# A change to a kernel

A Trainium2 kernel in raw Bass. Each change is traced through the code before it is run; then its result is given, and at the end why.

## The inputs

From the reference program:

~~~python
kernel_name = 'mk_flamingo_gated_d2_seqx_r8_7550d1'
~~~

The reference program's inputs, by name, type and shape:

~~~text
x: float32 [32, 100, 256]
ctx_512: float32 [32, 1444, 64]
g_xattn: float32 [2]
g_ffn: float32 [2]
L0_xattn_Wq: float32 [256, 256]
L0_xattn_Wkv_expand: float32 [512, 64]
L0_xattn_Wout: float32 [256, 256]
L0_ffn_router_w: float32 [8, 256]
L0_ffn_w_gate: float32 [8, 176, 256]
L0_ffn_w_up: float32 [8, 176, 256]
L0_ffn_w_down: float32 [8, 256, 176]
L1_xattn_Wq: float32 [2048, 256]
L1_xattn_w_kc_q: float32 [16, 128, 192]
L1_xattn_w_kc_kv: float32 [16, 128, 64]
L1_xattn_W_qr: float32 [16, 192, 64]
L1_xattn_W_kr: float32 [16, 64, 64]
L1_xattn_Wo: float32 [256, 2048]
L1_ffn_w1: float32 [1024, 256]
L1_ffn_b1: float32 [1024]
L1_ffn_gamma: float32 [1024]
L1_ffn_beta: float32 [1024]
L1_ffn_w2: float32 [256, 1024]
L1_ffn_b2: float32 [256]
~~~

## The kernel

This version passes the check below. Parts that the changes do not touch are left out, as marked.

~~~python
from contextlib import ExitStack
import concourse.bass as bass
from concourse import mybir
F32 = mybir.dt.float32
F32R = mybir.dt.float32r
BF16 = mybir.dt.bfloat16
U32 = mybir.dt.uint32
ALU = mybir.AluOpType
ACT = mybir.ActivationFunctionType
AX = mybir.AxisListType
B, S, D = 32, 100, 256
LK, DL = 1444, 64
G = 4
NG = B // G
T = G * S
# ... lines 16 to 18 left out
E, I = 8, 176
RAW = E * I * KT
IT = E * I // 128
HK, CQ, R = 128, 192, 64
HALF = CQ // 2
NT = 12
KP = 121
# ... lines 26 to 30 left out
PRIMED = 1
# ... lines 32 to 43 left out
def phase_load(nc, ctx, sem, io, m):
    loaded, gates = sem("inputs_loaded"), sem("gates_ready")
    with nc.Block() as block:
        @block.sync
        def _(sp):
            sp.dma_start(m.ident[:], io["ident"]).then_inc(loaded, 16)
            sp.dma_start(m.gates[:, 0:2], io["g_xattn"].partition_broadcast(128)).then_inc(loaded, 16)
            sp.dma_start(m.gates[:, 2:4], io["g_ffn"].partition_broadcast(128)).then_inc(loaded, 16)
            sp.wait_ge(loaded, 16 * 3)
        @block.scalar
        def _(a):
            a.wait_ge(loaded, 16 * 3)
            a.activation(m.tg[:], m.gates[:], ACT.Tanh).then_inc(gates, 1)
        @block.vector
        def _(v):
            v.memset(m.mhalf[:], -0.5).then_inc(gates, 1)
            v.wait_ge(loaded, 16 * 3)
            v.tensor_copy(m.identr[:], m.ident[:]).then_inc(gates, 1)
def phase_l0_attention(nc, outer, sem, io, m):
    NQ = 4
    counters = []
    with ExitStack() as ctx:
        sb = lambda n, s, d=F32: ctx.enter_context(nc.sbuf_tensor(n, s, d))
        ps = lambda n, s, d=F32: ctx.enter_context(nc.psum_tensor(n, s, d))
        def count(name):
            counters.append(sem(name))
            return counters[-1]
        wq_raw, wo, wk_raw, wv_raw = m.cvo[:, 0:KT, :], m.cvo[:, KT:2 * KT, :], m.cvo[0:DL, 2 * KT, :], m.cvo[0:DL, 2 * KT + 1, :]
        wq = [sb(f"a_wq{i}", [128, KT, D], F32R) for i in range(2)]
        wk = [sb(f"a_wk{i}", [DL, D], F32R) for i in range(2)]
        wv = [sb(f"a_wv{i}", [DL, D], F32R) for i in range(2)]
        lat = sb("a_lat", [S, B * DL])
# ... lines 76 to 79 left out
        latg = sb("a_latg", [S, G + 1, DL])
        stats, mv, ve, rstd = sb("a_stats", [S, G, 6]), sb("a_mv", [S, G, 2]), sb("a_ve", [S, G]), sb("a_rstd", [S, G])
        xn = sb("a_xn", [S, G, D])
        xt = [sb(f"a_xt{i}", [128, KT, T], F32R) for i in range(2)]
        latt = [sb(f"a_latt{i}", [DL, T], F32R) for i in range(2)]
        qt = sb("a_qt", [128, KT, T])
        kt = sb("a_kt", [128, KT, T])
# ... lines 87 to 99 left out
        w_loaded, w_ready = sem("a_w_loaded"), count("a_w_ready")
        x_first, x_rest, moe_split = sem("a_x_first"), sem("a_x_rest"), count("a_moe_split")
# ... lines 102 to 107 left out
        f_ready, x_added = count("a_f_ready"), count("a_x_added")
# ... lines 109 to 112 left out
        with nc.Block() as block:
            @block.sync
            def _(sp):
                for c in counters:
                    sp.sem_inc(c, PRIMED)
                sp.dma_start(wq_raw, io["L0_WqT"].rearrange("(k p) n -> p k n", p=128)).then_inc(w_loaded, 16)
                sp.dma_start(wk_raw, io["L0_WkvT"][:, 0:D]).then_inc(w_loaded, 16)
                sp.dma_start(wv_raw, io["L0_WkvT"][:, D:2 * D]).then_inc(w_loaded, 16)
                sp.dma_start(wo, io["L0_WoutT"].rearrange("(k p) n -> p k n", p=128)).then_inc(w_loaded, 16)
                sp.dma_start(lat[:].rearrange("s (b d) -> s b d", b=B),
                             io["ctx_512"][:, 0:S, :].rearrange("b s d -> s b d")).then_inc(w_loaded, 16)
                sp.dma_start(mask_raw[:], io["causal"]).then_inc(w_loaded, 16)
                sp.dma_start(headsel_raw[:], io["headsel"]).then_inc(w_loaded, 16)
# ... lines 126 to 128 left out
                for i, n in enumerate(("L0_gateT", "L0_upT", "L0_downT")):
                    w = io[n].rearrange("(k p) n -> p k n", p=128)
                    sp.dma_start(m.moe_raw[i].rearrange("p (k n) -> p k n", k=w.shape[1]), w).then_inc(m.moe_loaded, 16)
                sp.wait_ge(w_loaded, 16 * NLOAD)
                sp.wait_ge(x_first, 16)
                sp.wait_ge(x_rest, 16 * 3)
                sp.wait_ge(m.moe_loaded, 16 * 3)
            @block.gpsimd
            def _(g):
                g.wait_ge(w_loaded, 16 * NLOAD)
                with g.Fori(0, NG) as it:
                    g.wait_ge(dense_mm, PRIMED + it * ND)
                    g.tensor_copy(latg[:, 0:G, :].rearrange("s j d -> s (j d)"), lat[:, bass.ds(it * G * DL, G * DL)]).then_inc(latg_ready, 1)
# ... lines 142 to 144 left out
            def _(v):
                v.wait_ge(w_loaded, 16 * NLOAD)
                for raw, w in ((wq_raw, wq), (wk_raw, wk), (wv_raw, wv)):
                    v.tensor_copy(w[0][:], raw).then_inc(w_ready, 1)
                v.wait_ge(w_ready, PRIMED + 3)
                for raw, w in ((wq_raw, wq), (wk_raw, wk), (wv_raw, wv)):
                    v.tensor_tensor(w[1][:], raw, w[0][:].bitcast(F32), ALU.subtract).then_inc(w_ready, 1)
                v.tensor_copy(mask[:], mask_raw[:].unsqueeze(1).broadcast_to((S, 4, S))).then_inc(w_ready, 1)
                v.memset(va[:, :, :, HD], 1.0).then_inc(w_ready, 1)
                v.memset(latg[:, G, :], 0.0).then_inc(w_ready, 1)
                v.tensor_copy(identb[:], m.ident[:]).then_inc(w_ready, 1)
                v.tensor_copy(headsel[:], headsel_raw[:].unsqueeze(2).broadcast_to((128, 8, S))).then_inc(w_ready, 1)
                v.wait_ge(w_ready, PRIMED + NW)
# ... lines 158 to 166 left out
                def evacuate(it, n):
                    v.wait_ge(dense_mm, PRIMED + it * ND + n + 1)
                    src = s_ps[:, n % 4, 0:T]
                    if n < 3:
                        hi, lo = (xt[0][:, n, :], xt[1][:, n, :]) if n < 2 else (latt[0][:], latt[1][:])
                        src = src if n < 2 else s_ps[0:DL, 2, 0:T]
# ... lines 173 to 192 left out
                def group(it, more):
# ... lines 194 to 212 left out
                    def add_x(b):
                        v.wait_ge(f_ready, PRIMED + it * G + b + 1)
                        v.scalar_tensor_tensor(xg(b), f_ps[0:S, 0:D], m.tg[0:S, 0:1], xg(b), ALU.mult, ALU.add).then_inc(x_added, 1)
# ... lines 216 to 243 left out
                    v.wait_ge(x_added, PRIMED + (it + 1) * G)
                def split_moe():
                    v.wait_ge(m.moe_loaded, 16 * 3)
# ... lines 247 to 259 left out
                with v.Fori(0, NG - 1) as it:
                    group(it, True)
                group(NG - 1, False)
            @block.scalar
            def _(a):
                with a.Fori(0, NG) as it:
# ... lines 266 to 289 left out
            def _(pe):
                pe.wait_ge(w_ready, PRIMED + NW)
                parts = ((0, 0), (0, 1), (1, 0))
                def dense(it, n):
# ... lines 294 to 297 left out
                    o = s_ps[:, n % 4, 0:T]
# ... lines 299 to 324 left out
                def group(it, more):
# ... lines 326 to 335 left out
                    def turn_out(b):
                        nb = it * G + b
                        pe.wait_ge(cn_ready, PRIMED + nb + 1)
                        pe.wait_ge(x_added, PRIMED + nb)
# ... lines 340 to 386 left out
                for k in range(ND):
                    dense(0, k)
                with pe.Fori(0, NG - 1) as it:
                    group(it, True)
                group(NG - 1, False)
def phase_moe(nc, outer, sem, io, m):
    counters = []
    with ExitStack() as ctx:
        sb = lambda n, s, d=F32: ctx.enter_context(nc.sbuf_tensor(n, s, d))
        ps = lambda n, s, d=F32: ctx.enter_context(nc.psum_tensor(n, s, d))
        def count(name):
            counters.append(sem(name))
            return counters[-1]
        RING = 4
        wg, wu = m.wg, m.wu
        wd = [sb(f"b_wd{i}", [128, IT, D], F32R) for i in range(2)]
        wd_raw = m.moe_raw[2].rearrange("p (t n) -> p t n", t=IT)
# ... lines 404 to 410 stand in the diff
        xt = [sb(f"b_xt{i}", [128, KT, T], F32R) for i in range(2)]
        rmax, rdiff, rexp, rsum, rinv = (sb("b_rmax", [S, G]), sb("b_rdiff", [S, G, E]), sb("b_rexp", [S, G, E]),
                                         sb("b_rsum", [S, G]), sb("b_rinv", [S, G]))
# ... lines 414 to 420 stand in the diff
        act_hi, act_lo = sb("b_act_hi", [128, RING, T], F32R), sb("b_act_lo", [128, RING, T], F32R)
        gu_ps = ps("b_gu_ps", [128, 2, 3, 512])
        y_ps = ps("b_y_ps", [128, 2, 512])
        w_loaded, w_ready = sem("b_w_loaded"), count("b_w_ready")
        ln, rstd_ready, xn_ready = count("b_ln"), count("b_rstd_ready"), count("b_xn_ready")
        xt_ps_ready, split_hi, xt_ready = count("b_xt_ps_ready"), count("b_split_hi"), count("b_xt_ready")
        logits_ready, router, rexp_ready = count("b_logits_ready"), count("b_router"), count("b_rexp_ready")
# ... lines 428 to 433 stand in the diff
        NW = 4
        NR = 11 + 4 * G
        LN_AT = 4
        with nc.Block() as block:
            @block.sync
            def _(sp):
                for c in counters:
                    sp.sem_inc(c, PRIMED)
                sp.dma_start(wr_raw[:], io["L0_routerT"].rearrange("(k p) n -> p k n", p=128)).then_inc(w_loaded, 16)
                sp.dma_start(expert_raw.rearrange("p t n -> p (t n)"), io["expert_rows"]).then_inc(w_loaded, 16)
                sp.dma_start(iota8[:], io["iota8"].partition_broadcast(S)).then_inc(w_loaded, 16)
                sp.wait_ge(w_loaded, 16 * 3)
# ... lines 446 to 451 stand in the diff
                    g.wait_ge(ln, PRIMED + (it + 1) * (2 * G + 1))
                    g.tensor_tensor(rstd[:], ve[:], m.mhalf[0:S, 0:G], ALU.pow).then_inc(rstd_ready, 1)
                def group(it, more):
                    for t in range(IT):
                        g.wait_ge(hi_ready, PRIMED + it * IT + t + 1)
                        g.tensor_tensor(act_lo[:, t % RING, :], act[:, t % RING, :], act_hi[:, t % RING, :].bitcast(F32),
# ... lines 458 to 463 stand in the diff
                with g.Fori(0, NG - 1) as it:
                    group(it, True)
                group(NG - 1, False)
            @block.vector
            def _(v):
                def normalise_rows(it):
                    xg = lambda j: m.x[:, bass.ds((it * G + j) * D, D)]
                    layernorm_stats(v, xg, stats, mv, ve, G, ln, it * (2 * G + 1), m.carrier)
                    v.wait_ge(rstd_ready, PRIMED + it + 1)
                    for j in range(G):
                        v.tensor_scalar(xn[:, j, :], xg(j), mv[:, j, 0:1], rstd[:, j:j + 1],
                                        ALU.subtract, ALU.mult).then_inc(xn_ready, 1)
                def split_rows(it):
                    for k in range(KT):
                        v.wait_ge(xt_ps_ready, PRIMED + it * KT + k + 1)
                        v.tensor_copy(xt[0][:, k, :], gu_ps[:, 1, k, 0:T]).then_inc(split_hi, 1)
                        v.wait_ge(split_hi, PRIMED + it * KT + k + 1)
                        v.tensor_tensor(xt[1][:, k, :], gu_ps[:, 1, k, 0:T], xt[0][:, k, :].bitcast(F32),
                                        ALU.subtract).then_inc(xt_ready, 1)
                def group(it, more):
                    def gate(t):
                        i = it * IT + t
                        v.wait_ge(silu_ready, PRIMED + i + 1)
                        v.wait_ge(up_ready, PRIMED + i + 1)
                        v.tensor_tensor(gated[:, t % RING, :], silu[:, t % 2, :], gu_ps[:, t % 2, 1, 0:T], ALU.mult).then_inc(gated_ready, 1)
                    def weigh(t):
                        i = it * IT + t
# ... lines 491 to 494 left out
                        v.tensor_tensor(act[:, t % RING, :], gated[:, t % RING, :], gu_ps[:, t % 2, 2, 0:T], ALU.mult).then_inc(act_ready, 1)
# ... lines 496 to 540 left out
                    cps = gu_ps[0:E, 0, 2, 0:T]
                    v.tensor_copy(combt[0:E, :], cps).then_inc(combt_hi, 1)
                    v.wait_ge(combt_hi, PRIMED + it + 1)
                    v.tensor_tensor(combt[32:32 + E, :], cps, combt[0:E, :].bitcast(F32), ALU.subtract).then_inc(combt_ready, 1)
                    gate(3)
                    weigh(0)
                    weigh(1)
                    for t in range(4, IT):
                        gate(t)
                        weigh(t - 2)
                        if t == LN_AT + 2 and more:
                            normalise_rows(it + 1)
                    weigh(IT - 2)
                    if more:
                        split_rows(it + 1)
                    weigh(IT - 1)
                    v.wait_ge(down_done, PRIMED + (it + 1) * IT)
                    for h in range(2):
                        xs = m.x[:, bass.ds((it * G + 2 * h) * D, 2 * D)]
                        v.scalar_tensor_tensor(xs, y_ps[0:S, h, :], m.tg[0:S, 2:3], xs, ALU.mult, ALU.add).then_inc(x_added, 1)
                    v.wait_ge(x_added, PRIMED + (it + 1) * 2)
                normalise_rows(0)
                v.wait_ge(w_loaded, 16 * 3)
# ... lines 564 to 570 stand in the diff
                with v.Fori(0, NG - 1) as it:
                    group(it, True)
                group(NG - 1, False)
            @block.scalar
            def _(a):
                def group(it):
                    def swish(t):
                        i = it * IT + t
                        a.wait_ge(gate_ready, PRIMED + i + 1)
                        if t >= 2:
                            a.wait_ge(gated_ready, PRIMED + i - 1)
                        a.activation(silu[:, t % 2, :], gu_ps[:, t % 2, 0, 0:T], ACT.Silu).then_inc(silu_ready, 1)
                    def high(t):
                        i = it * IT + t
                        a.wait_ge(act_ready, PRIMED + i + 1)
                        if t >= RING:
                            a.wait_ge(down_done, PRIMED + i - RING + 1)
# ... lines 588 to 594 left out
                    for t in range(4, IT):
                        swish(t)
                        high(t - 2)
                    high(IT - 2)
                    high(IT - 1)
                a.activation(wd[0][:], wd_raw, ACT.Copy).then_inc(wd_hi_ready, 1)
                with a.Fori(0, NG) as it:
                    group(it)
            @block.tensor
            def _(pe):
                parts = ((0, 0), (0, 1), (1, 0))
                def turn_rows(it):
                    pe.wait_ge(xn_ready, PRIMED + (it + 1) * G)
                    for k in range(KT):
                        for j in range(G):
                            mm = pe.transpose(gu_ps[:, 1, k, j * S:(j + 1) * S], xn[:, j, k * 128:(k + 1) * 128], m.ident[0:S, 0:S])
                        mm.then_inc(xt_ps_ready, 1)
# ... lines 612 to 619 left out
                def group(it, more):
                    def rows_of(t):
                        n = it * IT + t
                        if t >= 2:
                            pe.wait_ge(gated_ready, PRIMED + n - 1)
                        for j, (w, done) in enumerate(((wg, gate_ready), (wu, up_ready))):
                            for i, (wi, x) in enumerate(parts):
                                for k in range(KT):
                                    mm = pe.matmul(gu_ps[:, t % 2, j, 0:T], w[wi][:, k, t * 128:(t + 1) * 128], xt[x][:, k, :],
                                                   start=(i == 0 and k == 0), stop=(i == 2 and k == KT - 1))
                            mm.then_inc(done, 1)
                    def spread(t):
                        if t >= 2:
                            pe.wait_ge(act_ready, PRIMED + it * IT + t - 1)
                        pe.matmul(gu_ps[:, t % 2, 2, 0:T], expert[:, t, :], combt[:], start=True, stop=True).then_inc(spread_ready, 1)
                    def down(t):
                        n = it * IT + t
                        pe.wait_ge(lo_ready, PRIMED + n + 1)
                        if t == 0:
                            pe.wait_ge(x_added, PRIMED + it * 2)
                        for b in range(G):
                            for i, (w, rows) in enumerate(((0, act_hi), (1, act_hi), (0, act_lo))):
                                mm = pe.matmul(y_ps[0:S, b // 2, (b % 2) * D:(b % 2 + 1) * D], rows[:, t % RING, b * S:(b + 1) * S], wd[w][:, t, :],
                                               start=(t == 0 and b % 2 == 0 and i == 0), stop=(t == IT - 1 and i == 2), skip_group_check=True)
# ... lines 644 to 647 left out
                    pe.wait_ge(act_ready, PRIMED + it * IT)
# ... lines 649 to 654 left out
                    for t in range(4, IT):
# ... lines 656 to 658 left out
                    spread(IT - 2)
                    if more:
                        pe.wait_ge(gated_ready, PRIMED + it * IT + IT - 1)
                        turn_rows(it + 1)
                    spread(IT - 1)
                    for t in range(IT - 4, IT):
                        if t == IT - 1 and more:
                            route(it + 1)
                        down(t)
                turn_rows(0)
                pe.wait_ge(w_ready, PRIMED + NW)
                route(0)
                pe.wait_ge(wd_lo_ready, PRIMED + 1)
                with pe.Fori(0, NG - 1) as it:
                    group(it, True)
                group(NG - 1, False)
def phase_l1_weights(nc, outer, sem, io, m):
    with ExitStack() as ctx:
        sb = lambda n, s, d=F32: ctx.enter_context(nc.sbuf_tensor(n, s, d))
        ps = lambda n, s, d=F32: ctx.enter_context(nc.psum_tensor(n, s, d))
# ... lines 679 to 685 stand in the diff
        m_mm, m_out, c_mm, c_out = sem("w_m_mm"), sem("w_m_out"), sem("w_c_mm"), sem("w_c_out")
# ... lines 687 to 699 stand in the diff
                for h in range(H):
                    if h >= 4:
                        pe.wait_ge(a_out, h - 3)
                    for k in range(KT):
                        mm = pe.matmul(a_ps[:, h % 4, k * CQ:(k + 1) * CQ], wq[:, h, k * 128:(k + 1) * 128], kcq[:, h, :], start=True, stop=True)
                    mm.then_inc(a_mm, 1)
                pe.wait_ge(loaded, 16 * 4)
                for h in range(H):
                    if h >= 2:
                        pe.wait_ge(m_out, h - 1)
                    for i in range(2):
                        mm = pe.matmul(b_ps[0:HALF, h % 2, i * DL:(i + 1) * DL], qr[:, h, i * HALF:(i + 1) * HALF], kr[:, h, :], start=True, stop=True)
                    mm.then_inc(m_mm, 1)
                for hh in range(H // 2):
                    if hh >= 2:
                        pe.wait_ge(c_out, hh - 1)
                    for c in range(2):
                        h = 2 * (4 * c + hh % 4) + hh // 4
                        mm = pe.matmul(b_ps[c * DL:(c + 1) * DL, 2 + hh % 2, 0:D], kckv[:, h, :], wo[:, h, :], start=True, stop=True)
# ... lines 719 to 728 left out
            def _(a):
                for h in range(H):
                    a.wait_ge(m_mm, h + 1)
                    src = b_ps[0:HALF, h % 2, 0:2 * DL].rearrange("p (i d) -> p i d", i=2)
# ... lines 733 to 736 left out
def phase_l1_attention(nc, outer, sem, io, m):
# ... lines 738 to 744 left out
    with ExitStack() as ctx:
        counters = []
        sb = lambda n, s, d=F32: ctx.enter_context(nc.sbuf_tensor(n, s, d))
        ps = lambda n, s, d=F32: ctx.enter_context(nc.psum_tensor(n, s, d))
        def count(name):
            counters.append(sem(name))
            return counters[-1]
        qcos, qsin = sb("c_qcos", [HALF, 2, S]), sb("c_qsin", [HALF, 2, S])
        kcos, ksin = sb("c_kcos", [KP, NT, DL]), sb("c_ksin", [KP, NT, DL])
        stats, mv, ve, rstd = sb("c_stats", [S, G, 6]), sb("c_mv", [S, G, 2]), sb("c_ve", [S, G]), sb("c_rstd", [S, G])
        xa, xr = sb("c_xa", [S, G, D]), sb("c_xr", [S, G, D])
        xt = [sb(f"c_xt{i}", [128, KT, T], F32R) for i in range(2)]
        rc, rs, rot = sb("c_rc", [HALF, 2, T]), sb("c_rs", [HALF, 2, T]), sb("c_rot", [HALF, 4, 2, T])
        q1 = sb("c_q1", [128, G, CH * CQS], F32R)
        q2 = sb("c_q2", [65, G, CH * CQS], F32R)
        kv, kva = sb("c_kv", [KP, NT, DL]), sb("c_kva", [KP, NT, DL])
        val, ones = sb("c_val", [KP, 2, NT, DL]), sb("c_ones", [KP, 32])
        k1 = [sb(f"c_k1{i}", [128, NT * KP], F32R) for i in range(2)]
        k2 = [sb(f"c_k2{i}", [65, NT * KP], F32R) for i in range(2)]
# ... lines 764 to 771 left out
        t_loaded, consts = sem("c_t_loaded"), count("c_consts")
        xa_loaded, xr_loaded, x_stored = sem("c_xa_loaded"), [sem(f"c_xr_loaded{j}") for j in range(G)], sem("c_x_stored")
# ... lines 774 to 777 left out
        kv_loaded, kv_roped, kva_ready = sem("c_kv_loaded"), count("c_kv_roped"), count("c_kva_ready")
        v_ready = count("c_v_ready")
        kt_ready, k1_hi, k1_ready, k2_ready = count("c_kt_ready"), count("c_k1_hi"), count("c_k1_ready"), count("c_k2_ready")
        maxs_ready, mneg_ready, row_loaded = count("c_maxs_ready"), count("c_mneg_ready"), [sem(f"c_row_loaded{i}") for i in range(CH)]
# ... lines 782 to 784 left out
        den_loaded, rdb_row, rdb_loaded = sem("c_den_loaded"), sem("c_rdb_row"), sem("c_rdb_loaded")
        f_ready, x_added = count("c_f_ready"), count("c_x_added")
# ... lines 787 to 821 left out
        with nc.Block() as block:
            @block.sync
            def _(sp):
                for c in counters:
                    sp.sem_inc(c, PRIMED)
                def load_rows(g):
                    sp.dma_start(xa[:], io["spill"][bass.ds(g * G, G)].rearrange("b s d -> s b d")).then_inc(xa_loaded, 16)
                def load_residual(b, j):
                    sp.dma_start(xr[:, j, :], io["spill"][bass.ds(b, 1)].rearrange("b s d -> (b s) d")).then_inc(xr_loaded[j], 16)
# ... lines 831 to 836 left out
                def spread_denominators(ch):
# ... lines 838 to 844 left out
                    for i in range(2):
                        sp.dma_start(rdb[i * DL:(i + 1) * DL, :], io["den"][i * HALFQ:(i + 1) * HALFQ].partition_broadcast(DL)).then_inc(rdb_loaded, 16)
                def load_row(ch, j, c, t0, t1):
                    for t in range(t0, t1):
                        sp.wait_ge(mneg_ready, PRIMED + ch * NQT + t + 1)
                        sp.sem_inc(m.carrier, 1)
                        sp.dma_start(q2[DL:DL + 1, j, c * CQS + t * 128:c * CQS + t * 128 + QT[t]].bitcast(F32), mneg[0:QT[t], c, t:t + 1].bitcast(F32)).then_inc(row_loaded[c], 16)
                def store_rows(b, j, more):
                    sp.wait_ge(x_added, PRIMED + b + 1)
                    sp.sem_inc(m.carrier, 1)
                    sp.dma_start(io["spill"][bass.ds(b, 1)].rearrange("b s d -> (b s) d"), xr[:, j, :]).then_inc(x_stored, 16)
# ... lines 856 to 898 left out
                with sp.Fori(0, NG - 1) as it:
                    group(it, True)
                    head(it + 1, True)
                group(NG - 1, False)
                spread_denominators(B * CH - 1)
                store_rows(B - 1, G - 1, False)
                for c in range(CH):
                    sp.wait_ge(row_loaded[c], B * NQT * 16)
                sp.wait_ge(kv_loaded, B * 48)
                sp.wait_ge(t_loaded, 16 * 4)
                sp.wait_ge(xa_loaded, 16 * NG)
                for j in range(G):
                    sp.wait_ge(xr_loaded[j], 16 * NG)
                sp.sem_inc(m.carrier, 1)
                sp.wait_ge(x_stored, 16 * B)
                sp.sem_inc(m.carrier, 1)
            @block.gpsimd
            def _(g):
# ... lines 917 to 919 left out
                def rotate_keys(b, a):
# ... lines 921 to 929 left out
                    if a == 2:
                        g.wait_ge(kv_roped, PRIMED + 2 * b + 2)
                        for i in range(2):
                            c0 = slice(i * DL // 2, (i + 1) * DL // 2)
                            c1 = slice((1 - i) * DL // 2, (2 - i) * DL // 2)
# ... lines 935 to 939 left out
                def copy_keys(b, j):
                    g.wait_ge(k1_hi, PRIMED + (b + 1) * 3)
                    g.sem_inc(m.carrier, 1)
                    g.tensor_copy(k2[j % 2][0:DL, :], k1[j % 2][0:DL, :]).then_inc(k2_ready, 1)
# ... lines 944 to 953 left out
                def add_pair(it, u, j, c, q):
                    k = keys_of(2 * q)
                    g.wait_ge(exp_ready, PRIMED + 4 * (it * NP + u + 1))
                    g.wait_ge(acc_ready, PRIMED + ACC * ((it * G + j) * CH + c) + max(q - 2, 1) * (q > 1))
                    g.sem_inc(m.carrier, 1)
                    g.tensor_tensor(psum[0:k, u % 2, :], p[0:k, 2 * u % 4, :], p[0:k, (2 * u + 1) % 4, :], ALU.add).then_inc(psum_ready, 1)
                def group(it, more):
                    for u, j, c, q in pairs():
                        b, at = it * G + j, c * CP + q
                        add_pair(it, u, j, c, q)
                        if more or j + 1 < G:
                            if at < 3:
                                rotate_keys(b + 1, at)
                            if at == 4:
                                g.wait_ge(pv_done, PRIMED + b * CT)
                                place_values(b + 1, (j + 1) % 2)
                        if at == 5 and j + 1 < G:
# ... lines 971 to 976 stand in the diff
                    rotate_keys(0, i)
                place_values(0, 0)
                head(0)
                with g.Fori(0, NG - 1) as it:
                    group(it, True)
                    head(it + 1)
                group(NG - 1, False)
            @block.vector
            def _(v):
                def row_stats(n):
                    v.wait_ge(xa_loaded, 16 * (n + 1))
                    layernorm_stats(v, lambda j: xa[:, j, :], stats, mv, ve, G, ln, n * (2 * G + 1), m.carrier)
                def normalise_rows(n):
                    v.wait_ge(rstd_ready, PRIMED + n + 1)
                    for j in range(G):
                        v.tensor_scalar(xa[:, j, :], xa[:, j, :], mv[:, j, 0:1], rstd[:, j:j + 1],
                                        ALU.subtract, ALU.mult).then_inc(xn_ready, 1)
                def split_rows(n):
                    for k in range(KT):
                        v.wait_ge(xt_ps_ready, PRIMED + n * KT + k + 1)
                        v.tensor_copy(xt[0][:, k, :], m_ps[:, k, 0:T]).then_inc(split_hi, 1)
                        v.wait_ge(split_hi, PRIMED + n * KT + k + 1)
                        v.tensor_tensor(xt[1][:, k, :], m_ps[:, k, 0:T], xt[0][:, k, :].bitcast(F32), ALU.subtract).then_inc(xt_ready, 1)
                def split_keys(b, j):
                    for k in range(3):
                        cols = slice(k * 4 * KP, (k + 1) * 4 * KP)
                        v.wait_ge(k1_hi, PRIMED + b * 3 + k + 1)
                        v.tensor_tensor(k1[j % 2][DL:128, cols], m_ps[0:DL, k, 0:4 * KP], k1[j % 2][0:DL, cols].bitcast(F32),
# ... lines 1005 to 1015 left out
                def add_x(b, j, n):
                    v.wait_ge(f_ready, PRIMED + b + 1)
                    v.wait_ge(xr_loaded[j], 16 * (n + 1))
                    v.scalar_tensor_tensor(xr[:, j, :], m_ps[0:S, 2, 0:D], m.tg[0:S, 1:2], xr[:, j, :], ALU.mult, ALU.add).then_inc(x_added, 1)
# ... lines 1020 to 1028 left out
                def head(gi, prev):
                    def low_queries(pair):
                        v.wait_ge(q1_ready, PRIMED + 4 * (gi * (H // 2) + pair + 1))
                        v.sem_inc(m.carrier, 1)
                        for half in range(2):
                            rows = slice(half * DL, (half + 1) * DL)
                            v.tensor_tensor(q2[0:DL, :, head_cols(2 * pair + half)], o_ps[rows, 0:T].rearrange("p (b s) -> p b s", b=G),
# ... lines 1036 to 1038 left out
                    for i in range(H):
                        n = gi * H + i
                        v.wait_ge(wide_ready, PRIMED + n + 1)
                        for a in range(2):
                            if i >= 1:
                                v.wait_ge(rot_ready, PRIMED + 2 * n - 1 + a)
                            for dst, tab, half in ((rc, qcos, a), (rs, qsin, 1 - a)):
                                v.tensor_tensor(dst[:, a, :].rearrange("p (b s) -> p b s", b=G),
                                                wide_bank(i, half)[0:HALF, 0:T].rearrange("p (b s) -> p b s", b=G),
# ... lines 1048 to 1062 left out
                def group(it, more):
                    for u, j, c, q in pairs():
                        ch = (it * G + j) * CH + c
                        if (j, c) != (0, 0) and q == 4:
                            normalise(ch - 1, 1 - c)
                        for half in range(2):
                            what, *at = beside(j, (u % BP) * 2 + half)
                            if what == "keys":
                                split_keys(it * G + at[0], at[0])
                            if what == "max":
                                reduce_max((it * G + at[0]) * CH + at[1], at[1], at[2])
                            if what == "project":
                                add_x(it * G + at[0], at[0], it)
                            if what == "rows" and j == G - 1 and more:
                                split_rows(it + 1)
                            if half == 0 and u > 0:
                                add_sums(ch if q > 0 else ch - 1, (q - 1) % CP, it * NP + u - 1)
                        if (j, c) != (0, 0) and q == 2:
                            invert(ch - 1)
                        if more and (j, c, q) == (G - 1, 0, 4):
                            row_stats(it + 1)
# ... lines 1084 to 1094 stand in the diff
                with v.Fori(0, NG - 1) as it:
                    group(it, True)
                    head(it + 1, True)
                group(NG - 1, False)
                add_sums(B * CH - 1, CP - 1, NG * NP - 1)
                invert(B * CH - 1)
                normalise(B * CH - 1, 1)
                add_x(B - 1, G - 1, NG - 1)
                v.wait_ge(x_added, PRIMED + B)
            @block.scalar
            def _(a):
                def copy_queries(gi, pair):
                    a.wait_ge(q_ps_ready, PRIMED + gi * (H // 2) + pair + 1)
                    a.sem_inc(m.carrier, 1)
                    for i in range(2):
                        for half in range(2):
                            a.activation(q1[half * DL:(half + 1) * DL, :, head_cols(2 * pair + i)],
                                         o_ps[i * DL:(i + 1) * DL, 0:T].rearrange("p (b s) -> p b s", b=G), ACT.Copy).then_inc(q1_ready, 1)
                def copy_keys(b, j):
                    for k in range(3):
                        a.wait_ge(kt_ready, PRIMED + b * 3 + k + 1)
                        a.activation(k1[j % 2][0:DL, k * 4 * KP:(k + 1) * 4 * KP], m_ps[0:DL, k, 0:4 * KP], ACT.Copy).then_inc(k1_hi, 1)
# ... lines 1117 to 1159 left out
                with a.Fori(0, NG - 1) as it:
                    group(it)
                    head(it + 1, True)
                group(NG - 1)
                drain_sums(B * CH - 1)
            @block.tensor
            def _(pe):
                def turn_rows(n):
                    pe.wait_ge(xn_ready, PRIMED + (n + 1) * G)
                    for k in range(KT):
                        for j in range(G):
                            mm = pe.transpose(m_ps[:, k, j * S:(j + 1) * S], xa[:, j, k * 128:(k + 1) * 128], m.ident[0:S, 0:S])
                        mm.then_inc(xt_ps_ready, 1)
                def turn_keys(b, j):
                    pe.wait_ge(kva_ready, PRIMED + (b + 1) * 2)
                    pe.sem_inc(m.carrier, 1)
                    for k in range(3):
                        for r in range(4 * k, 4 * k + 4):
                            mm = pe.transpose(m_ps[0:DL, k, (r - 4 * k) * KP:(r - 4 * k + 1) * KP], kva[:, r, :], m.ident[0:KP, 0:KP])
# ... lines 1179 to 1186 left out
                def sums(ch):
                    pe.wait_ge(acc_ready, PRIMED + ACC * (ch + 1))
                    for q in range(4):
                        mm = pe.matmul(m_ps[q * 32:(q + 1) * 32, 0, 0:QUART], ones[:], acc[:, q * QUART:(q + 1) * QUART], start=True, stop=True)
# ... lines 1191 to 1196 left out
                def head(gi, prev):
                    def wide(i):
                        if i >= 2:
                            pe.wait_ge(roped, PRIMED + 4 * (gi * H + i - 1))
                        for a in range(2):
                            for q, (w, x) in enumerate(parts):
                                for k in range(KT):
                                    mm = pe.matmul(wide_bank(i, a)[0:HALF, 0:T], m.a[w][:, k, HEADS[i], a * HALF:(a + 1) * HALF], xt[x][:, k, :],
                                                   start=(q == 0 and k == 0), stop=(q == 2 and k == KT - 1))
                        mm.then_inc(wide_ready, 1)
                    def absorbed(pair):
# ... lines 1208 to 1214 left out
                        for a in range(2):
                            for half in range(2):
                                i = 2 * pair + half
                                mm = pe.matmul(o_ps[half * DL:(half + 1) * DL, 0:T], m.mqk[:, a, HEADS[i], :], rot[:, i % 4, a, :], start=(a == 0), stop=(a == 1))
                        mm.then_inc(q_ps_ready, 1)
                    pe.wait_ge(xt_ready, PRIMED + (gi + 1) * KT)
                    for i in range(H):
# ... lines 1222 to 1235 left out
                        if what == "max":
# ... lines 1237 to 1240 left out
                            if at[2] == MAX_FIRST and prev:
                                pe.wait_ge(x_added, PRIMED + gi * G)
                            maxima(gi * G, 0, 0, at[2])
                    absorbed(H // 2 - 1)
                def group(it, more):
                    def scores(w, j, c, r):
# ... lines 1247 to 1254 left out
                        for i in range(2):
# ... lines 1256 to 1261 left out
                            mm = pe.matmul(o, k2[j % 2][:, r * KP:r * KP + k], q2[:, j, cols], start=False, stop=True)
                            mm.then_inc(s_ready, 1)
                    def values(w, j, c, r):
# ... lines 1265 to 1272 left out
                        for i in range(2):
                            mm = pe.matmul(o_ps[i * DL:(i + 1) * DL, 0:HALFQ], val[0:k, j % 2, r, :], p[0:k, w % 4, i * HALFQ:(i + 1) * HALFQ],
                                           start=(r == 0), stop=(r == NT - 1))
                        mm.then_inc(pv_done, 1)
                    def job(j, slot):
                        b = it * G + j
                        what, *at = beside(j, slot)
                        if what == "den" and at[0] >= 0:
# ... lines 1281 to 1284 left out
                            else:
                                pe.wait_ge(x_added, PRIMED + b)
# ... lines 1287 to 1296 left out
                        if what == "max":
                            if at[1:] == [0, 0]:
                                pe.wait_ge(k1_ready, PRIMED + (b + 2) * 3)
                                if j > 0:
                                    pe.wait_ge(x_added, PRIMED + b)
                            if at[1:] == [1, 0] and j == 0:
                                pe.wait_ge(q1_ready, PRIMED + 2 * (it + 1) * H)
                            if (slot == 3 and j > 0) or slot == 15:
                                pe.wait_ge(od_ready, PRIMED + b * CH + slot // 15)
                            maxima(it * G + at[0], *at)
                        if what == "rows" and j == G - 1 and more:
                            pe.wait_ge(od_ready, PRIMED + b * CH + 1)
                            turn_rows(it + 1)
                    for u, j, c, q in pairs():
                        for w in (2 * u, 2 * u + 1):
                            scores(w, j, c, w % NT)
                        job(j, (u % BP) * 2)
                        if u > 0:
                            for w in (2 * u - 2, 2 * u - 1):
                                values(w, w // CT, w // NT % CH, w % NT)
# ... lines 1317 to 1324 stand in the diff
                    head(it + 1, True)
                group(NG - 1, False)
                pe.wait_ge(x_added, PRIMED + B - 1)
                sums(B * CH - 1)
                pe.wait_ge(od_ready, PRIMED + B * CH)
                project(B - 1)
def phase_l1_ffn(nc, outer, sem, io, m):
    FT = F // 128
    P = 128
    NTL = B * S // P
    CK = 5
    NCK = NTL // CK
    RING = 8
    LAST = 8
    with ExitStack() as ctx:
        counters = []
        sb = lambda n, s, d=F32: ctx.enter_context(nc.sbuf_tensor(n, s, d))
        ps = lambda n, s, d=F32: ctx.enter_context(nc.psum_tensor(n, s, d))
        def count(name):
            counters.append(sem(name))
            return counters[-1]
# ... lines 1346 to 1349 left out
        ones = sb("d_ones", [128, 128])
# ... lines 1351 to 1370 left out
        x_loaded = [sem(f"d_x_loaded{c}") for c in range(NCK)]
        w_loaded, loaded, pre_done, w_sum = sem("d_w_loaded"), sem("d_loaded"), count("d_pre_done"), count("d_w_sum")
# ... lines 1373 to 1382 left out
        y_ready, x_added, stored, res_ready = count("d_y_ready"), count("d_x_added"), sem("d_stored"), count("d_res_ready")
# ... lines 1384 to 1386 left out
        with nc.Block() as block:
            @block.sync
            def _(sp):
                for c in counters:
                    sp.sem_inc(c, PRIMED)
                rows_in = io["spill"].rearrange("b s d -> (b s) d").rearrange("(t p) d -> p t d", p=P)
# ... lines 1393 to 1396 left out
                sp.dma_start(w1r[:], io["L1_w1T"].rearrange("(k p) n -> p k n", p=128)).then_inc(w_loaded, 16)
                sp.dma_start(w2r[:], io["L1_w2T"].rearrange("(k p) n -> p k n", p=128)).then_inc(w_loaded, 16)
                for t, n in ((b2, "L1_ffn_b2"), (b1, "L1_ffn_b1"), (gamma, "L1_ffn_gamma"), (beta, "L1_ffn_beta")):
                    sp.dma_start(t[:], io[n].partition_broadcast(P)).then_inc(loaded, 16)
                for c in range(1, NCK):
                    load_rows(c)
                for i in range(NTL):
                    sp.wait_ge(x_added, PRIMED + i + 1)
# ... lines 1405 to 1407 left out
                sp.wait_ge(w_loaded, 16 * 2)
                sp.wait_ge(loaded, 16 * 4)
                sp.wait_ge(stored, 16 * NTL)
            @block.gpsimd
            def _(g):
# ... lines 1413 to 1417 left out
                g.wait_ge(loaded, 16 * 4)
                for i in range(NTL + 4):
# ... lines 1420 to 1433 left out
                    if t is not None:
                        g.wait_ge(b2_ready, PRIMED + 1)
                        g.wait_ge(x_loaded[t // CK], 16)
                        if t >= RING:
                            g.wait_ge(x_added, PRIMED + t - RING + 1)
                        g.tensor_tensor(res[:, t % RING, :], rows[:, t, :], b2[:], ALU.add).then_inc(res_ready, 1)
            @block.vector
            def _(v):
# ... lines 1442 to 1485 left out
                def step(i, ahead, second):
# ... lines 1487 to 1521 left out
                    if t is not None:
# ... lines 1523 to 1525 left out
                        v.scalar_tensor_tensor(rows[:, t, :], y_ps[:, t % 2, 0:D], hdeq[:, t:t + 1], res[:, t % RING, :], ALU.mult, ALU.add).then_inc(x_added, 1)
# ... lines 1527 to 1533 left out
                    if i == 3:
                        v.wait_ge(loaded, 16 * 4)
# ... lines 1536 to 1540 left out
                pre(v.memset(ones[:], 1.0))
                pre(v.tensor_copy(identb[:], m.ident[:]))
                v.wait_ge(w_loaded, 16 * 2)
# ... lines 1544 to 1556 left out
                v.wait_ge(loaded, 16 * 4)
# ... lines 1558 to 1563 left out
                v.wait_ge(x_added, PRIMED + NTL)
# ... lines 1565 to 1592 left out
            def _(pe):
                def turn_rows(c):
                    pe.wait_ge(vec, PRIMED + (c + 1) * NX)
                    for k in range(KT):
                        if c * KT + k > 0:
                            pe.wait_ge(xt_ready, PRIMED + c * KT + k)
                        for j in range(CK):
                            mm = pe.transpose(t_ps[:, 0, j * P:(j + 1) * P], xq[:, j, k * 128:(k + 1) * 128], identb[:])
                        mm.then_inc(xt_ps_ready, 1)
                pe.wait_ge(pre_done, PRIMED + 5)
                pe.matmul(h_ps[:, 0, 0:2], ones[:], wabs[:], start=True, stop=True).then_inc(w_sum, 1)
                turn_rows(0)
                pe.wait_ge(w1_ready, PRIMED + 3)
                for i in range(NTL + LAST):
# ... lines 1607 to 1618 left out
                    if t is not None:
                        pe.wait_ge(ht_ready, PRIMED + t + 1)
                        pe.wait_ge(w2_ready, PRIMED + 3)
                        if t >= 2:
                            pe.wait_ge(x_added, PRIMED + t - 1)
# ... lines 1624 to 1634 left out
                    if i % CK == CK - 1 and i // CK + 1 < NCK:
                        turn_rows(i // CK + 1)
class Shared:
    pass
def build(nc, io):
    with ExitStack() as outer:
        sb = lambda n, s, d=F32: outer.enter_context(nc.sbuf_tensor(n, s, d))
        sem = lambda n: outer.enter_context(nc.semaphore(n))
        m = Shared()
        m.ident, m.identr = sb("ident", [128, 128]), sb("identr", [128, 128], F32R)
        m.gates, m.tg = sb("gates", [128, 4]), sb("tanh_gates", [128, 4])
        m.mhalf = sb("minus_half", [128, G])
        m.carrier = sem("wait_carrier")
        io["spill"] = nc.dram_tensor("x_spill", (B, S, D), F32, kind="Internal").ap()
        io["den"] = nc.dram_tensor("l1_denominators", (CQS,), F32, kind="Internal").ap()
        with ExitStack() as l1:
            sl = lambda n, s, d=F32: l1.enter_context(nc.sbuf_tensor(n, s, d))
            m.a = [sl(f"l1_a{i}", [128, KT, H, CQ], F32R) for i in range(2)]
            m.mqk = sl("l1_mqk", [HALF, 2, H, DL])
            m.cvo = sl("l1_cvo", [128, H // 2, D])
            with nc.sbuf_tensor("x_rows", [S, B * D], F32) as m.x, nc.sbuf_tensor("raw_weights", [128, 3 * RAW], F32) as early:
                m.moe_raw = [early[:, i * RAW:(i + 1) * RAW] for i in range(3)]
                m.wq = early[:, 0:H * D].rearrange("p (h d) -> p h d", h=H)
# ... lines 1658 to 1664 stand in the diff
                phase_l1_weights(nc, outer, sem, io, m)
            phase_l1_attention(nc, outer, sem, io, m)
        phase_l1_ffn(nc, outer, sem, io, m)
def rope_tables(length, dim):
    import numpy as np
    f32 = np.float32
    inv = f32(1.0) / np.power(f32(10000.0), np.arange(0, dim, 2, dtype=f32) / f32(dim)).astype(f32)
    f = np.arange(length, dtype=f32)[:, None] * inv[None, :].astype(f32)
    return np.repeat(np.sin(f), 2, axis=-1).astype(f32), np.repeat(np.cos(f), 2, axis=-1).astype(f32)
def constants():
    import numpy as np
    c = {}
    c["ident"] = np.eye(128, dtype=np.float32)
    q, k = np.arange(S)[:, None], np.arange(S)[None, :]
    c["causal"] = np.where(k <= q, 0.0, -1e30).astype(np.float32)
    c["headsel"] = (np.arange(128)[:, None] // HD == np.arange(8)[None, :]).astype(np.float32)
    row_expert = np.arange(E * I) // I
# ... lines 1682 to 1687 left out
    c["qcos"] = np.ascontiguousarray(np.stack([cos[:, :HALF].T, cos[:, HALF:].T], 1))
    c["qsin"] = np.ascontiguousarray(np.stack([sin[:, HALF:].T, -sin[:, :HALF].T], 1))
    sin, cos = rope_tables(LK, DL)
# ... lines 1691 to 1693 left out
    hd = DL // 2
# ... lines 1695 to 1697 left out
def kernel(**inputs):
# ... lines 1699 to 1720 left out
    arrays, io = {}, {}
    for n, v in lay.items():
        arrays[f"in_{n}"] = v
        io[n] = nc.dram_tensor(f"in_{n}", v.shape, F32, kind="ExternalInput").ap()
    io["out"] = nc.dram_tensor("out_rows", (B, S, D), F32, kind="ExternalOutput").ap()
# ... lines 1726 to 1728 left out
~~~

## The check

Each version is built for the chip and then run in the instruction-level simulator with its race detector on. The run must end, and the outputs must be finite and agree with the reference within bounds. A version can fail by a data race, a semaphore race, a deadlock, NaN or inf, wrong values, a read of memory that it has not written, or a refusal by the build. The simulator fills memory that was never written with NaN and refuses most reads of bytes that still belong to an earlier tile.

## Change 1, to the kernel above

~~~diff
--- before.py
+++ after.py
@@ -404,7 +404,7 @@
         wr_raw = sb("b_wr_raw", [128, KT, E])
         wr = [sb(f"b_wr{i}", [128, KT, E], F32R) for i in range(2)]
         expert_raw = m.cvo[0:40].rearrange("p a n -> p (a n)")[:, 0:E * I].rearrange("p (t n) -> p t n", t=IT)
-        expert = sb("b_expert", [40, IT, 128], F32R)
+        expert = sb("b_expert", [128, IT, 128], F32R)
         iota8 = sb("b_iota8", [S, E])
         stats, mv, ve, rstd = sb("b_stats", [S, G, 6]), sb("b_mv", [S, G, 2]), sb("b_ve", [S, G]), sb("b_rstd", [S, G])
         xn = sb("b_xn", [S, G, D])
@@ -414,7 +414,7 @@
         rprob, top, topi, topf = sb("b_rprob", [S, G, E]), sb("b_top", [S, G, 8]), sb("b_topi", [S, G, 8], U32), sb("b_topf", [S, G, 2])
         wsum, winv, wtop = sb("b_wsum", [S, G]), sb("b_winv", [S, G]), sb("b_wtop", [S, G, 2])
         comb1, comb2, comb = sb("b_comb1", [S, G, E]), sb("b_comb2", [S, G, E]), sb("b_comb", [S, G, E])
-        combt = sb("b_combt", [40, T], F32R)
+        combt = sb("b_combt", [128, T], F32R)
         silu = sb("b_silu", [128, 2, T])
         gated = sb("b_gated", [128, RING, T])
         act = sb("b_act", [128, RING, T])
@@ -428,6 +428,7 @@
         combt_ps_ready, combt_hi, combt_ready = count("b_combt_ps_ready"), count("b_combt_hi"), count("b_combt_ready")
         gate_ready, up_ready, spread_ready = count("b_gate_ready"), count("b_up_ready"), count("b_spread_ready")
         silu_ready, gated_ready, act_ready, down_done = count("b_silu_ready"), count("b_gated_ready"), count("b_act_ready"), count("b_down_done")
+        w_zero = count("b_w_zero")
         wd_hi_ready, wd_lo_ready = count("b_wd_hi_ready"), count("b_wd_lo_ready")
         hi_ready, lo_ready = count("b_hi_ready"), count("b_lo_ready")
         x_added = count("b_x_added")
@@ -446,6 +447,10 @@
                 sp.wait_ge(wd_lo_ready, PRIMED + 1)
                 sp.dma_start(m.wq, io["L1_xattn_Wq"].rearrange("(h k) d -> k h d", k=HK)).then_inc(m.l1_loaded, 16)
                 sp.dma_start(m.kcq, io["L1_xattn_w_kc_q"].rearrange("h k q -> k h q")).then_inc(m.l1_loaded, 16)
+                for n in range(NG):
+                    sp.wait_ge(x_added, PRIMED + (n + 1) * 2)
+                    sp.dma_start(io["spill"][n * G:(n + 1) * G].rearrange("b s d -> s b d"),
+                                 m.x[:, n * G * D:(n + 1) * G * D].rearrange("s (b d) -> s b d", b=G)).then_inc(m.spilled, 16)
             @block.gpsimd
             def _(g):
                 def deviation(it):
@@ -458,6 +463,7 @@
                                         ALU.subtract).then_inc(lo_ready, 1)
                         if t == LN_AT and more:
                             deviation(it + 1)
+                g.memset(expert[:].bitcast(F32), 0.0).then_inc(w_zero, 1)
                 deviation(0)
                 g.wait_ge(wd_hi_ready, PRIMED + 1)
                 g.tensor_tensor(wd[1][:], wd_raw, wd[0][:].bitcast(F32), ALU.subtract).then_inc(wd_lo_ready, 1)
@@ -564,7 +570,8 @@
                 v.tensor_copy(wr[0][:], wr_raw[:]).then_inc(w_ready, 1)
                 v.wait_ge(w_ready, PRIMED + 1)
                 v.tensor_tensor(wr[1][:], wr_raw[:], wr[0][:].bitcast(F32), ALU.subtract).then_inc(w_ready, 1)
-                v.tensor_copy(expert[:], expert_raw).then_inc(w_ready, 1)
+                v.wait_ge(w_zero, PRIMED + 1)
+                v.tensor_copy(expert[0:40], expert_raw).then_inc(w_ready, 1)
                 v.memset(combt[:].bitcast(F32), 0.0).then_inc(w_ready, 1)
                 v.wait_ge(w_ready, PRIMED + NW)
                 split_rows(0)
@@ -679,7 +686,7 @@
         wq, kcq = m.wq, m.kcq
         qr, kr = sb("w_qr", [R, H, CQ]), sb("w_kr", [R, H, DL])
         kckv, wo = sb("w_kckv", [128, H, DL]), sb("w_wo", [128, H, D])
-        loaded, spilled = sem("w_loaded"), sem("w_spilled")
+        loaded = sem("w_loaded")
         a_ps = ps("w_a_ps", [128, 4, 512])
         b_ps = ps("w_b_ps", [128, 4, 512])
         a_mm, a_hi, a_out = sem("w_a_mm"), sem("w_a_hi"), sem("w_a_out")
@@ -687,13 +694,12 @@
         with nc.Block() as block:
             @block.sync
             def _(sp):
-                sp.dma_start(io["spill"].rearrange("b s d -> s b d"), m.x[:].rearrange("s (b d) -> s b d", b=B)).then_inc(spilled, 16)
                 sp.dma_start(qr[:], io["L1_qrT"]).then_inc(loaded, 16)
                 sp.dma_start(kr[:], io["L1_krT"]).then_inc(loaded, 16)
                 sp.dma_start(kckv[:], io["L1_xattn_w_kc_kv"].rearrange("h k d -> k h d")).then_inc(loaded, 16)
                 sp.dma_start(wo[:], io["L1_WoT"].rearrange("(h k) o -> k h o", k=HK)).then_inc(loaded, 16)
                 sp.wait_ge(loaded, 16 * 4)
-                sp.wait_ge(spilled, 16)
+                sp.wait_ge(m.spilled, 16 * NG)
             @block.tensor
             def _(pe):
                 pe.wait_ge(m.l1_loaded, 16 * 2)
@@ -971,6 +977,10 @@
                             copy_keys(b + 1, j + 1)
                         if at == 5 and j + 1 == G and more:
                             deviation(it + 1)
+                for i in range(2):
+                    g.memset(k2[i][DL:DL + 1, :].bitcast(F32), 1.0).then_inc(consts, 1)
+                g.wait_ge(consts, PRIMED + 2)
+                g.memset(ones[:], 1.0).then_inc(consts, 1)
                 deviation(0)
                 g.wait_ge(t_loaded, 16 * 4)
                 for i in range(3):
@@ -1084,11 +1094,7 @@
                         if more and (j, c, q) == (G - 1, 1, 0):
                             normalise_rows(it + 1)
                 row_stats(0)
-                for i in range(2):
-                    v.memset(k2[i][DL:DL + 1, :].bitcast(F32), 1.0).then_inc(consts, 1)
-                v.memset(ones[:], 1.0).then_inc(consts, 1)
                 normalise_rows(0)
-                v.wait_ge(consts, PRIMED + 3)
                 v.wait_ge(t_loaded, 16 * 4)
                 split_rows(0)
                 head(0, False)
@@ -1317,8 +1323,8 @@
                         job(j, (u % BP) * 2 + 1)
                     for w in (NU - 2, NU - 1):
                         values(w, G - 1, CH - 1, w % NT)
+                turn_rows(0)
                 pe.wait_ge(consts, PRIMED + 3)
-                turn_rows(0)
                 head(0, False)
                 with pe.Fori(0, NG - 1) as it:
                     group(it, True)
@@ -1658,7 +1664,7 @@
                 m.kcq = early[:, H * D:H * (D + CQ)].rearrange("p (h q) -> p h q", h=H)
                 m.wg, m.wu = ([m.a[j][:].rearrange("p k h q -> p (k h q)")[:, i * RAW:(i + 1) * RAW].rearrange("p (k n) -> p k n", k=KT)
                                for i in range(2)] for j in range(2))
-                m.moe_loaded, m.l1_loaded = sem("moe_loaded"), sem("l1_loaded")
+                m.moe_loaded, m.l1_loaded, m.spilled = sem("moe_loaded"), sem("l1_loaded"), sem("x_spilled")
                 phase_load(nc, outer, sem, io, m)
                 phase_l0_attention(nc, outer, sem, io, m)
                 phase_moe(nc, outer, sem, io, m)
~~~

### Trace

1. Hunks in order.
   - `expert` goes from 40 to 128 partitions, and `combt` from 40 to 128.
   - A new counter `w_zero` is made with `count`.
   - The sync queue of `phase_moe` gains NG waits on `x_added` and NG stores from `m.x` to `spill`, on `m.spilled`.
   - GpSimd gains a memset of `expert` before `deviation(0)`. Vector waits on `w_zero` and copies only `expert[0:40]`.
   - `phase_l1_weights` drops its own `spilled` and its one large store, and waits for `m.spilled` at `16 * NG`.
   - In `phase_l1_attention` the memsets of `k2` row 64 and of `ones` move from Vector to GpSimd, with a wait on `consts` between. Vector loses its wait on `consts`. `turn_rows(0)` moves ahead of the PE wait on `consts`.
   - `m.spilled` is created beside `m.l1_loaded`.

2. Shapes and space. IT = 8*176/128 = 11, so `expert` takes 11*128*4 = 5632 bytes a partition before and after. `combt` takes 400*4 = 1600. The Bass notes say a tensor of fewer partitions reserves its bytes on all 128 anyway, so no space is added.

3. Does `spread` now read unwritten rows? The matmul is `pe.matmul(gu_ps[:, t % 2, 2, 0:T], expert[:, t, :], combt[:], ...)`, so K goes from 40 to 128.
   - Stationary rows 40..127: `g.memset(expert[:].bitcast(F32), 0.0)` writes all 128 partitions.
   - Moving rows 40..127: the line `v.memset(combt[:].bitcast(F32), 0.0)` is unchanged but takes the whole tensor, so it now covers 128 rows.
   - Later writers of `combt` touch only 0:8 and 32:40. Rows 40..127 stay 0, and 0*0 adds nothing to the sum. The output stays [128, 400] in one bank (1600 of 2048 bytes).
   Values are unchanged and every row has a writer.

4. Can the GpSimd zeroing land on top of the copied rows? The memset carries `.then_inc(w_zero, 1)`. `w_zero` comes from `count`, so sync primes it to 1, and Vector holds at `v.wait_ge(w_zero, PRIMED + 1)` = 2. Both the priming and the memset are needed. The copy `v.tensor_copy(expert[0:40], expert_raw)` has [40, 11, 128] on both sides, and `v.wait_ge(w_loaded, 16 * 3)` precedes it. The write over the zeros is therefore ordered.

5. Is PE ordered behind the memset? `w_ready` still gets four increments: `wr[0]`, `wr[1]`, `expert`, `combt`. PE waits at PRIMED + 4 = 5. The third of these is issued only after the `w_zero` wait, so PE reaches the memset through it. The GpSimd neighbour `deviation(0)` writes `rstd` after a wait on `ln`, elsewhere in memory. Vector's `normalise_rows(0)` does need `rstd_ready`, but the memset ahead of that on GpSimd waits for nothing, so no cycle forms.

6. Is each spill store issued after its rows are final? Sync waits `x_added` at PRIMED + (n+1)*2: 3 for n = 0, 9 for n = 3, 17 for n = 7. Vector does two `scalar_tensor_tensor(...).then_inc(x_added, 1)` a group, h = 0 and 1, over columns (it*4 + 2h)*256 to +512. Together these cover it*1024..(it+1)*1024, just the slice `m.x[:, n * G * D:(n + 1) * G * D]`. All 2*8 = 16 increments come from Vector, plus 1 for the priming, giving 17 at the last trip. No other engine increments it in the printed lines, so each threshold names one state.

7. Does anything write `m.x` while a store reads it? Group it+1 normalises from its own columns into `xn`, and writes only its own columns at its end. `early` is a separate allocation, so the DMAs into `m.wq` and `m.kcq` do not touch `m.x`. No overlap remains.

8. Do stores outlive their block safely? `phase_moe` does not wait on `m.spilled`. `m.x` is held by the `with` that also encloses `phase_l1_weights`, and sync there waits `m.spilled` at 16*8 = 128 before the block ends. Eight DMAs share one semaphore; the Trainium skill's DMA page warns that an intermediate count does not say which transfer landed. Only the full 128 is waited on, and that needs every increment of all eight. The 8 slices `spill[n*4:(n+1)*4]` are disjoint in DRAM, and `load_rows` reads them in the following phase.

9. Could the new sync waits block the work they wait for? Before them sync issues the `wr_raw`, `expert_raw` and `iota8` loads and both L1 loads, after `wd_lo_ready`, which GpSimd raises once `wd_hi_ready` comes from Scalar. Nothing printed after the loop on sync is awaited by Vector in this block. `m.l1_loaded` is awaited only by PE in the next phase. No cycle.

10. Attention constants. GpSimd runs the `k2[0]` and `k2[1]` memsets (partition 64, 12*121 = 1452 elements), waits `consts` at 3, then memsets `ones`, giving 4 = PRIMED + 3. The wait at 3 needs the priming plus both memsets, and the third increment comes after it, so it cannot be met early. Both targets are SBUF, which GpSimd may write.

11. What did the removed Vector wait protect? It was `v.wait_ge(consts, PRIMED + 3)`. The printed Vector work reads `xa`, `m_ps`, `k1`, `o_ps` among others, and writes `q2[0:DL]` among others, none of it `k2` or `ones`. Readers of `k2` and `ones` are the PE `scores` and `sums`, and PE keeps `pe.wait_ge(consts, PRIMED + 3)` ahead of `head(0, False)`. GpSimd's `copy_keys` writes `k2` rows 0:64, disjoint from row 64. Left-out Vector and Scalar lines cannot be inspected for another use of `consts`.

12. Does `turn_rows(0)` ahead of that wait lose an order? It waits `xn_ready` at PRIMED + 4 = 5, reads `xa` and `m.ident`, and writes `m_ps`. All four `xa` rows are normalised by then, and `m_ps` has no earlier user on PE in this phase. Vector's `split_rows(0)` waits `xt_ps_ready`. GpSimd `deviation(0)` follows its memsets and one wait that those memsets satisfy, so `rstd_ready` arrives and the chain moves.

13. Names. `m.spilled` is assigned in `build` before `phase_load`, so both phases find it. The local `spilled` is gone, and its printed uses with it. Semaphores rise by one on net; the full total cannot be formed from the printed lines.

14. Weighing. No fault was found. The riskiest new access is the store of `m.x` slices running beside Vector's updates and across a block boundary. It is closed by `sp.wait_ge(x_added, PRIMED + (n + 1) * 2)` on the front and `sp.wait_ge(m.spilled, 16 * NG)` at the back. The residue is a hidden user of `consts`. The forecast is a pass.

Verdict before the run: it passes the check (chance of passing: 89 in 100).

### Result

The version passed the check. It also gave the right result on a Trainium2 chip.

## Why change 1 passed

A near version failed with a data race:

~~~text
RaceCondition: Serialization hazard (Pool instruction with Q7 core 0 writing SBUF partitions 64-79 then Pool instruction with Q7 core 4 writing SBUF partitions 64-79): the earlier instruction is Pool instruction #128 and engine Pool is only synchronized with Pool instructions through #126 when the current instruction issues; two Q7 cores both reading, or both writing, the same 16 SBUF partitions at the same time can corrupt data and hang the Pool engine (seen on trn2 hardware). Make the Pool engine wait for the earlier instruction's completion before it issues the current one.
Earlier instruction:
[cut]
~~~

From that version to this one:

~~~diff
--- before.py
+++ after.py
@@ -980,4 +980,5 @@
                 for i in range(2):
                     g.memset(k2[i][DL:DL + 1, :].bitcast(F32), 1.0).then_inc(consts, 1)
+                g.wait_ge(consts, PRIMED + 2)
                 g.memset(ones[:], 1.0).then_inc(consts, 1)
                 deviation(0)
~~~

The place most likely to break is the moved constants on GpSimd. `g.memset(k2[i][DL:DL + 1, :].bitcast(F32), 1.0)` starts at partition 64, and Q7 cores are counted from the operand's start partition, so core 0 serves 64-79. `ones` is `[KP, 32]`, 121 partitions from 0, so core 4 serves 64-79 there. The buffers differ, yet two cores write the same 16 partitions.

Program order does not hold core 4 back: the GPSIMD skill page says consecutive Pool instructions are no barrier between cores. `g.wait_ge(consts, PRIMED + 2)` supplies the order. The value 3 needs the priming and both `k2` increments, and the third increment comes only after the wait.

The near version lacks only that line. Its message names core 0 then core 4 writing 64-79, with Pool synchronised only through #126 when #128 was the earlier instruction. The listing of both instructions is cut, but core 0 on 64-79 fits a `k2` memset, core 4 there fits `ones`, and the one added line stands between them; #128 is likely the second `k2` memset. The write-write rule comes from the message. The two `k2` memsets share a start and so a core. In the kernel before the change Vector did these memsets, so no Q7 core took part.

The trace in hindsight. Step 10 decided it: it named the wait and counted its value, 3, correctly, but asked only whether `consts` could be met early and whether GpSimd may write SBUF. It did not ask why the wait stands between two different buffers, so the Q7 overlap on partitions 64-79 was left unexamined; step 14 ranked the spill store as riskiest instead.



Step 11 rested partly on left-out Vector and Scalar lines that might use `consts`; the pass settles that doubt for the simulated run. The semaphore total in step 13 also fits, since the build succeeded.

To carry over. When memsets move to GpSimd, map each operand's Q7 cores from its own start partition; where two neighbouring Pool instructions give the same 16 partitions to different cores, look for a completion wait between them even if the tensors differ.
